# A change to a kernel

A Trainium2 kernel in raw Bass. Each change is traced through the code before it is run; then its result is given, and at the end why.

## The inputs

From the reference program:

~~~python
kernel_name = 'mk_xattn_seq_d2_seqx_r4_5fe2f9'
~~~

The reference program's inputs, by name, type and shape:

~~~text
x: float32 [32, 256, 256]
ctx_1024: float32 [32, 120, 256]
L0_xattn_Wq: float32 [256, 256]
L0_xattn_bq: float32 [256]
L0_xattn_Wk: float32 [256, 256]
L0_xattn_bk: float32 [256]
L0_xattn_Wv: float32 [256, 256]
L0_xattn_bv: float32 [256]
L0_xattn_Wo: float32 [256, 256]
L0_xattn_bo: float32 [256]
L0_xattn_W1: float32 [256, 1024]
L0_xattn_b1: float32 [1024]
L0_xattn_W2: float32 [1024, 256]
L0_xattn_b2: float32 [256]
L0_xattn_ln_q_g: float32 [256]
L0_xattn_ln_q_b: float32 [256]
L0_xattn_ln_ff_g: float32 [256]
L0_xattn_ln_ff_b: float32 [256]
L1_xattn_gamma: float32 [256]
L1_xattn_beta: float32 [256]
~~~

## The kernel

This version passes the check below. Parts that the changes do not touch are left out, as marked.

~~~python
from collections import namedtuple
from contextlib import ExitStack
import concourse.bass as bass
from concourse import mybir
F32 = mybir.dt.float32
F32R = mybir.dt.float32r
ALU = mybir.AluOpType
ACT = mybir.ActivationFunctionType
AX = mybir.AxisListType
Batch = namedtuple("Batch", "half slot")
def number(b):
    return 2 * b.half + b.slot
def done(b, per=1, k=None):
    return per * number(b) + (per if k is None else k)
def wait(eng, sem, count):
    if not isinstance(count, int) or count > 0:
        eng.wait_ge(sem, count)
def build(nc, x, ctx, Wq, bq, Wk, bk, Wv, bv, Wo, bo, W1, b1, W2, b2,
          ln_q_g, ln_q_b, ln_ff_g, ln_ff_b, gamma, beta, out):
    P = 128
    B, LQ, D = x.shape
    LK = ctx.shape[1]
    FF = W1.shape[1]
    H = 16
    DH = D // H
    QT = LQ // P
    KD = D // P
    PAIRS = H // 2
    NU = FF // (2 * P)
    BANK = 512
    VW = 32
    KVW = D + 2
    PARTS = 3
    LN_EPS = 1e-5
    Z_EPS = 1e-6
    SCALE = float(DH) ** -0.5
    assert QT == 2 and KD == 2 and B % 2 == 0 and B >= 8 and QT * D == BANK and SCALE == 0.25
    es = ExitStack()
    with es:
        def sb(name, shape, dt=F32):
            return es.enter_context(nc.sbuf_tensor(name, shape, dt))
        def sem(name):
            return es.enter_context(nc.semaphore(name))
        wq_hi, wq_lo = sb("wq_hi", [P, KD, D], F32R), sb("wq_lo", [P, KD, D], F32R)
        wk_hi, wk_lo = sb("wk_hi", [P, KD, D], F32R), sb("wk_lo", [P, KD, D], F32R)
        wv_hi, wv_lo = sb("wv_hi", [P, KD, D], F32R), sb("wv_lo", [P, KD, D], F32R)
        wo_hi, wo_lo = sb("wo_hi", [P, KD, D], F32R), sb("wo_lo", [P, KD, D], F32R)
        w1_hi, w1_lo = sb("w1_hi", [P, KD, FF], F32R), sb("w1_lo", [P, KD, FF], F32R)
        w2_hi, w2_lo = sb("w2_hi", [P, FF // P, D], F32R), sb("w2_lo", [P, FF // P, D], F32R)
        cols = sb("cols", [P, 7, KD])
        bq_sum, bq_col = sb("bq_sum", [P, KD]), sb("bq_col", [P, KD])
        b1_stat = sb("b1_stat", [P, FF], F32R)
        ones = sb("ones", [P, LQ])
        ones_r = sb("ones_r", [P, LQ], F32R)
        bv_wide = sb("bv_wide", [P, KD, P])
        bo_all, b2_all = sb("bo_all", [P, D]), sb("b2_all", [P, D])
        gamma_all, beta_all = sb("gamma_all", [P, D]), sb("beta_all", [P, D])
        ident = sb("ident", [P, P])
        minus_half = sb("minus_half", [P, QT])
# ... lines 60 to 72 left out
        k_stack = sb("k_stack", [P, 2, PAIRS, LK], F32R)
        v_aug = sb("v_aug", [LK, 2, H, VW])
# ... lines 75 to 83 left out
        c_hi, c_lo = sb("c_hi", [LK, KVW], F32R), sb("c_lo", [LK, KVW], F32R)
# ... lines 85 to 98 left out
        wq_raw = hn
        rows = probs[0:1].rearrange("o h q -> o (h q)")[:, 0:4 * D + FF]
        b1_row = th[0:1].rearrange("o i n -> o (i n)")
        w1_in = act_f[:].rearrange("p u (i n) -> p (u i n)", i=2).rearrange("p (k n) -> p k n", k=KD)
        w2_in = x2_tiles[:].rearrange("p i t e -> p (i t e)").rearrange("p (c n) -> p c n", n=D)
        wqkvo_in = x3_tiles[:].rearrange("p i t e -> p (i t e)").rearrange("p (i k n) -> p i k n", i=4, k=KD)
        S = es.enter_context(nc.psum_tensor("S", [P, 4, BANK], F32))
        X = es.enter_context(nc.psum_tensor("X", [P, 4, BANK], F32))
        w_loaded, small_loaded = sem("w_loaded"), sem("small_loaded")
        passed, dve_consts, dve_setup, pe_setup, stacks_set, ident_set = (
            sem(n) for n in ("passed", "dve_consts", "dve_setup", "pe_setup", "stacks_set", "ident_set"))
        x_loaded = [sem(f"x_loaded{i}") for i in range(2)]
        c_loaded = [sem(f"c_loaded{i}") for i in range(2)]
        q_stacked, k_stacked, max_stacked, stored = (sem(n) for n in ("q_stacked", "k_stacked", "max_stacked", "stored"))
# ... lines 113 to 129 left out
            sem(n) for n in ("c_mined", "c_hid", "c_split", "x_bo_set", "var1", "rstd1", "var2", "rstd2", "x1_b2_set",
                             "a_split", "x2_mined", "var3", "rstd3"))
        mean_set, shift_set, y_set, yg_set, y_out_set = (sem(n) for n in ("mean_set", "shift_set", "y_set", "yg_set", "y_out_set"))
        W_COUNT, SMALL_COUNT, SETUP_STEPS = 16 * 6, 16 * 14, 7
        block = es.enter_context(nc.Block())
        def periods(eng, period):
            def line(n):
                return [Batch(m // 2, m % 2) if 0 <= m < B else None for m in (n + 1, n, n - 1, n - 2, n - 3)]
            for n in range(-1, 4):
                period(eng, *line(n))
            with eng.Fori(0, B // 2 - 3) as j:
                period(eng, Batch(j + 2, 1), Batch(j + 2, 0), Batch(j + 1, 1), Batch(j + 1, 0), Batch(j, 1))
                period(eng, Batch(j + 3, 0), Batch(j + 2, 1), Batch(j + 2, 0), Batch(j + 1, 1), Batch(j + 1, 0))
            for n in range(B - 2, B + 3):
                period(eng, *line(n))
        def settled(eng):
            eng.sem_inc(passed)
        def is_first(b):
            return isinstance(b.half, int) and b == Batch(0, 0)
        @block.sync
        def _(sp):
            def load(b):
                for sem_ in (x_bo_set, cT_ps, k_phi_set, c_split):
                    wait(sp, sem_, number(b) - 1)
                sp.dma_start(xs[:, b.slot], x[bass.ds(number(b), 1)].rearrange("b (t p) d -> p (b t) d", p=P)
                             ).then_inc(x_loaded[b.slot], 16)
                sp.dma_start(cs[:, b.slot], ctx[bass.ds(number(b), 1)].rearrange("b k d -> k (b d)")
                             ).then_inc(c_loaded[b.slot], 16)
            load(Batch(0, 0))
            load(Batch(0, 1))
            for i, v in enumerate((bq, bk)):
                for g in range(KD):
                    sp.dma_start(cols[:, i, g:g + 1], v[g * P:(g + 1) * P].rearrange("(j r o) -> r j o", r=2 * DH, o=1),
                                 allow_slow_non_contiguous=True).then_inc(small_loaded, 16)
            for i, v in ((2, bv), (3, ln_q_g), (4, ln_q_b), (5, ln_ff_g), (6, ln_ff_b)):
                sp.dma_start(cols[:, i], v.rearrange("(k p) -> p k", p=P), allow_slow_non_contiguous=True).then_inc(small_loaded, 16)
            for i, v in enumerate((bo, b2, gamma, beta)):
                sp.dma_start(rows[:, i * D:(i + 1) * D], v.rearrange("(a d) -> a d", a=1)).then_inc(small_loaded, 16)
            sp.dma_start(rows[:, 4 * D:], b1.rearrange("(a d) -> a d", a=1)).then_inc(small_loaded, 16)
            for i, w in enumerate((Wq, Wk, Wv, Wo)):
                sp.dma_start(wqkvo_in[:, i], w.rearrange("(k p) n -> p k n", p=P)).then_inc(w_loaded, 16)
            sp.dma_start(w1_in, W1.rearrange("(k p) n -> p k n", p=P)).then_inc(w_loaded, 16)
            sp.dma_start(w2_in, W2.rearrange("(k p) n -> p k n", p=P)).then_inc(w_loaded, 16)
            def store(d):
                sp.wait_ge(y_out_set, done(d))
                sp.dma_start(out[bass.ds(number(d), 1)].rearrange("b (t p) d -> p (b t) d", p=P), y_out
                             ).then_inc(stored, 16)
            def period(sp, g, f, a, d, e):
                if g is not None and not (isinstance(g.half, int) and g.half == 0):
                    load(g)
                if a is not None:
                    sp.wait_ge(maxT_set, done(a))
                    sp.dma_start(q_stack[96:100].bitcast(F32), max_T[:].bitcast(F32)).then_inc(max_stacked, 16)
                if f is not None:
                    if is_first(f):
                        sp.wait_ge(stacks_set, 6)
                    if a is not None:
                        sp.wait_ge(st_ps, done(a, PAIRS))
                        settled(sp)
                    sp.wait_ge(k_split, done(f))
                    settled(sp)
                    for part, src in enumerate((k_hi, k_lo, k_hi)):
                        for ab in range(2):
                            r = 32 * part + DH * ab
                            sp.dma_start(k_stack[r:r + DH, ab].bitcast(F32), src[64 * ab:64 * ab + 64].bitcast(F32)
                                         ).then_inc(k_stacked, 16)
                    sp.wait_ge(q_split, done(f))
                    for part, src in enumerate((q_hi, q_hi, q_lo)):
                        sp.dma_start(q_stack[32 * part:32 * part + 32].bitcast(F32), src[:].bitcast(F32)
                                     ).then_inc(q_stacked, 16)
                if e is not None:
                    store(e)
            periods(sp, period)
            sp.wait_ge(stored, 16 * B)
        K_DMAS, Q_DMAS = PARTS * 2, PARTS
        @block.tensor
        def _(pe):
            def split_mm(out_, stat, mov, n):
                parts = [(c, s, m) for c in range(n) for s, m in ((0, 1), (1, 0), (0, 0))]
                for i, (c, s, m) in enumerate(parts):
                    last = nc.tensor.matmul(out_, stat(c, s), mov(c, m), start=(i == 0), stop=(i == len(parts) - 1))
                return last
            pe.wait_ge(w_loaded, W_COUNT)
            pe.wait_ge(small_loaded, SMALL_COUNT)
            pe.wait_ge(dve_consts, 4)
            for m in range(KD):
                for k in range(KD):
                    last = nc.tensor.matmul(X[:, 0, m:m + 1], wq_raw[:, k, m * P:(m + 1) * P], cols[:, 4, k:k + 1],
                                            start=(k == 0), stop=(k == KD - 1))
            last.then_inc(pe_setup, 1)
            for n in range(FF // BANK):
                for k in range(KD):
                    last = nc.tensor.matmul(S[0:1, n, :], cols[:, 6, k:k + 1], w1_in[:, k, n * BANK:(n + 1) * BANK],
                                            start=(k == 0), stop=(k == KD - 1))
            last.then_inc(pe_setup, 1)
            for k in range(KD):
                nc.tensor.matmul(X[:, 1, 0:D], bv_wide[:, k], wqkvo_in[:, 3, k], start=(k == 0), stop=False)
            nc.tensor.matmul(X[:, 1, 0:D], ones[0:1, 0:P], rows[:, 0:D], start=False, stop=True).then_inc(pe_setup, 1)
            for i in range(1, 4):
                bank = (X[:, 2, 0:D], X[:, 2, D:2 * D], X[:, 3, 0:D])[i - 1]
                last = nc.tensor.matmul(bank, ones[0:1, 0:P], rows[:, i * D:(i + 1) * D], start=True, stop=True)
            last.then_inc(pe_setup, 1)
            pe.wait_ge(ident_set, 2)
            pe.wait_ge(dve_setup, SETUP_STEPS)
            pe.wait_ge(stacks_set, 6)
            def rows_to_columns(out_, src):
                for k in range(KD):
                    for t in range(QT):
                        last = nc.tensor.transpose(out_[:, k * LQ + t * P:k * LQ + (t + 1) * P],
                                                   src[:, t, k * P:(k + 1) * P], ident[:])
                return last
# ... lines 241 to 248 left out
            def attention_rows(d):
                pe.wait_ge(aug_set, done(d, 2))
                pe.wait_ge(probs_set, done(d, PAIRS))
                for t in range(QT):
                    for G in range(H // 4):
                        last = nc.tensor.transpose(S[:, t, G * P:(G + 1) * P], aug[:, G, t * P:(t + 1) * P], ident[:])
                last.then_inc(aug_ps, 1)
            def q_phi_columns(e, d):
                pe.wait_ge(q_phi_set, done(e))
                if d is not None:
                    pe.wait_ge(maxT_set, done(d))
                rows_to_columns(X[:, 1], q_phi).then_inc(qpT_ps, 1)
            def project_v(f, d):
                pe.wait_ge(cT_split, done(f))
                if d is not None:
                    pe.wait_ge(aug_set, done(d, 2))
                split_mm(X[0:LK, 3, 0:D], lambda c, s: (cT_hi, cT_lo)[s][:, c],
                         lambda c, m: (wv_hi, wv_lo)[m][:, c], KD).then_inc(v_ps, 1)
# ... lines 267 to 274 left out
            def attention_columns(d, f, e):
                pe.wait_ge(cn_set, done(d))
                if f is not None:
                    pe.wait_ge(cT_split, done(f))
                elif e is not None:
                    pe.wait_ge(x2_set, done(e))
                rows_to_columns(X[:, 0], cn).then_inc(cnT_ps, 1)
# ... lines 282 to 308 left out
            def project_o(d):
                pe.wait_ge(cnT_split, done(d))
                for t in range(QT):
                    last = split_mm(X[:, 0, t * D:(t + 1) * D], lambda c, s: (cnT_hi, cnT_lo)[s][:, c, t * P:(t + 1) * P],
                                    lambda c, m: (wo_hi, wo_lo)[m][:, c], KD)
                last.then_inc(wo_ps, 1)
            def x_columns(f):
                pe.wait_ge(xn_set, done(f))
                pe.wait_ge(v_copied, done(f))
                rows_to_columns(X[:, 3], xn).then_inc(xT_ps, 1)
# ... lines 319 to 331 left out
            def project_q(f):
                pe.wait_ge(xT_split, done(f))
                for g in range(KD):
                    last = split_mm(X[:, 3, g * LQ:(g + 1) * LQ],
                                    lambda c, s: (wq_hi, wq_lo)[s][:, c, g * P:(g + 1) * P],
                                    lambda c, m: (xT_hi, xT_lo)[m][:, c], KD)
                last.then_inc(q_ps, 1)
            def hidden_columns(d):
                pe.wait_ge(hn_set, done(d))
                rows_to_columns(X[:, 0], hn).then_inc(hT_ps, 1)
# ... lines 342 to 361 left out
            def max_columns(a):
                pe.wait_ge(max_split, done(a))
                pe.wait_ge(kv_split, done(a, KD, 1))
                for t in range(QT):
                    last = nc.tensor.transpose(X[0:4 * PAIRS, 1, t * P:(t + 1) * P], max_parts[:, t].bitcast(F32), ident[:])
                last.then_inc(maxT_ps, 1)
# ... lines 368 to 379 left out
            def scores_T(a, p):
                if p == 0:
                    pe.wait_ge(max_stacked, 16 * done(a))
                    pe.wait_ge(max_set, done(a, 2 * QT))
                if p >= 4:
                    pe.wait_ge(probs_set, done(a, PAIRS, p - 3))
                for ab in range(2):
                    last = nc.tensor.matmul(S[0:LK, p % 4, ab * LQ:(ab + 1) * LQ], k_stack[0:100, ab, p],
                                            q_stack[0:100, p], start=True, stop=True)
                last.then_inc(st_ps, 1)
            def attend(a, d, f, G):
                pe.wait_ge(probs_set, done(a, PAIRS, 2 * G + 2))
                if G == 0:
                    pe.wait_ge(v_copied, done(a))
                    if d is not None:
                        pe.wait_ge(act_set, done(d, NU))
                    elif f is not None:
                        pe.wait_ge(q_split, done(f))
                        pe.wait_ge(kv_split, done(a, KD))
                for c in range(4):
                    h = 4 * G + c
                    last = nc.tensor.matmul(X[32 * c:32 * c + VW, 2 + G // 2, (G % 2) * LQ:(G % 2 + 1) * LQ],
                                            v_aug[:, a.slot, h], probs[:, h], start=True, stop=True)
                if G % 2 == 1:
                    last.then_inc(pv_ps, 1)
            def period(pe, g, f, a, d, e):
                if f is not None:
                    context_columns(f, e)
                if e is not None:
                    q_phi_columns(e, d)
                if d is not None:
                    attention_rows(d)
                if f is not None:
                    project_v(f, d)
                    project_k(f, a, d, e)
                if d is not None:
                    attention_columns(d, f, e)
                if e is not None:
                    linear_attention(e, d)
                if d is not None:
                    project_o(d)
                if f is not None:
                    x_columns(f)
                if a is not None:
                    linear_state(a, f, d, e)
                    scores(a, d, e, 0, 0)
                    scores(a, d, e, 0, 1)
                if f is not None:
                    project_q(f)
                if d is not None:
                    hidden_columns(d)
                if a is not None:
                    scores(a, d, e, 1, 0)
                if d is not None:
                    ffn_up(d, f, a, 0, 0)
                    ffn_up(d, f, a, 0, 1)
                if a is not None:
                    scores(a, d, e, 1, 1)
                if d is not None:
                    for u in range(1, NU - 1):
                        ffn_up(d, f, a, u, 0)
                        ffn_up(d, f, a, u, 1)
                    ffn_up(d, f, a, NU - 1, 0)
                if a is not None:
                    max_columns(a)
                if d is not None:
                    ffn_up(d, f, a, NU - 1, 1)
                    ffn_down(d, 0)
                    ffn_down(d, 1)
                if a is not None:
                    for p in range(4):
                        scores_T(a, p)
                if d is not None:
                    ffn_down(d, 2)
                if a is not None:
                    scores_T(a, 4)
                    scores_T(a, 5)
                if d is not None:
                    ffn_down(d, 3)
                if a is not None:
                    scores_T(a, 6)
                    scores_T(a, 7)
                    for G in range(H // 4):
                        attend(a, d, f, G)
            periods(pe, period)
        @block.scalar
        def _(act):
            def columns_hi(dst, bank):
                return nc.scalar.copy(dst[:], X[:, bank].rearrange("p (k q) -> p k q", k=KD))
            def period(act, g, f, a, d, e):
                def copy_attention(i):
                    act.wait_ge(pv_ps, done(d, 2, i + 1))
                    nc.scalar.copy(aug[:, 2 * i:2 * i + 2], X[:, 2 + i].rearrange("p (g q) -> p g q", g=2)
                                   ).then_inc(aug_set, 1)
# ... lines 474 to 531 left out
                def hidden_hi(u):
                    act.wait_ge(act_set, done(d, NU, u + 1))
                    if u == 0:
                        wait(act, f2_ps, number(d))
                    nc.scalar.copy(a_hi[:, u], act_f[:, u]).then_inc(a_hid, 1)
                def gate(u):
                    act.wait_ge(f1_ps, done(d, NU, u + 1))
                    wait(act, act_set, done(d, NU, u - 1))
                    nc.scalar.activation(th[:, u % 2], X[:, 2 + u % 2], ACT.Tanh, scale=0.5).then_inc(th_set, 1)
                if d is not None:
                    for u in range(NU):
# ... lines 543 to 547 left out
                        act.wait_ge(st_ps, done(a, PAIRS, p + 1))
                        nc.scalar.activation(probs[:, 2 * p:2 * p + 2], S[0:LK, p % 4].rearrange("k (h q) -> k h q", h=2),
                                             ACT.Exp).then_inc(probs_set, 1)
            act.wait_ge(dve_setup, SETUP_STEPS)
            act.wait_ge(stacks_set, 6)
            act.wait_ge(small_loaded, SMALL_COUNT)
            periods(act, period)
        @block.vector
        def _(dve):
            V = nc.vector
            V.memset(ones[:], 1.0).then_inc(dve_consts, 1)
            dve.wait_ge(dve_consts, 1)
            dve.wait_ge(small_loaded, SMALL_COUNT)
            for k in range(KD):
                last = V.tensor_scalar(bv_wide[:, k], ones[:, 0:P], cols[:, 2, k:k + 1], None, ALU.mult)
            last.then_inc(dve_consts, 1)
            V.memset(minus_half[:], -0.5).then_inc(dve_consts, 1)
            def chunks(w, order):
                return [w[:, k].rearrange(order, g=KD, r=2 * DH) for k in range(KD)]
            raw, permuted = "p (g j r) -> p g r j", "p (g r j) -> p g r j"
            dve.wait_ge(w_loaded, W_COUNT)
            for dst, src in zip(chunks(wq_raw, permuted), chunks(wqkvo_in[:, 0], raw)):
                last = V.tensor_copy(dst, src)
            last.then_inc(dve_consts, 1)
            V.memset(k_stack[:].bitcast(F32), 0.0).then_inc(stacks_set, 1)
            V.memset(v_aug[:], 0.0).then_inc(stacks_set, 1)
            V.tensor_copy(ones_r[:], ones[:])
            dve.wait_ge(stacks_set, 2)
            V.memset(v_aug[:, :, :, DH:DH + 1], 1.0).then_inc(stacks_set, 1)
            V.memset(k_stack[96:98, 0].bitcast(F32), 1.0).then_inc(stacks_set, 1)
            V.memset(k_stack[96:100, 1].bitcast(F32), 1.0).then_inc(stacks_set, 1)
            dve.wait_ge(stacks_set, 5)
            V.memset(k_stack[96:98, 1].bitcast(F32), 0.0).then_inc(stacks_set, 1)
            V.memset(c_hi[:, D:D + 1].bitcast(F32), 1.0)
            V.memset(c_hi[:, D + 1:KVW].bitcast(F32), 0.0)
            V.memset(c_lo[:, D:KVW].bitcast(F32), 0.0)
            V.memset(b1_stat[:].bitcast(F32), 0.0).then_inc(dve_setup, 1)
            dve.wait_ge(dve_consts, 4)
            dve.wait_ge(pe_setup, 2)
            for k in range(KD):
                V.tensor_scalar(wq_raw[:, k], wq_raw[:, k], cols[:, 3, k:k + 1], SCALE, ALU.mult, ALU.mult)
                V.tensor_scalar(w1_in[:, k], w1_in[:, k], cols[:, 5, k:k + 1], None, ALU.mult)
            V.tensor_scalar(w2_in, w2_in, 0.5, None, ALU.mult).then_inc(dve_setup, 1)
            for dst, src in zip(chunks(wk_hi, permuted), chunks(wqkvo_in[:, 1], raw)):
                V.tensor_copy(dst, src)
            V.tensor_copy(wv_hi[:], wqkvo_in[:, 2])
            V.tensor_copy(wo_hi[:], wqkvo_in[:, 3]).then_inc(dve_setup, 1)
            dve.wait_ge(dve_setup, 3)
            V.tensor_copy(wq_hi[:], wq_raw[:])
            V.tensor_copy(w1_hi[:], w1_in)
            V.tensor_copy(w2_hi[:], w2_in).then_inc(dve_setup, 1)
            for dst, src, hi in zip(chunks(wk_lo, permuted), chunks(wqkvo_in[:, 1], raw), chunks(wk_hi, permuted)):
                V.tensor_tensor(dst, src, hi.bitcast(F32), ALU.subtract)
            V.tensor_tensor(wv_lo[:], wqkvo_in[:, 2], wv_hi[:].bitcast(F32), ALU.subtract)
            V.tensor_tensor(wo_lo[:], wqkvo_in[:, 3], wo_hi[:].bitcast(F32), ALU.subtract)
            dve.wait_ge(dve_setup, 4)
            V.tensor_tensor(wq_lo[:], wq_raw[:], wq_hi[:].bitcast(F32), ALU.subtract)
            V.tensor_tensor(w1_lo[:], w1_in, w1_hi[:].bitcast(F32), ALU.subtract)
            V.tensor_tensor(w2_lo[:], w2_in, w2_hi[:].bitcast(F32), ALU.subtract)
            dve.wait_ge(pe_setup, 4)
            V.tensor_tensor(bq_sum[:], X[:, 0, 0:KD], cols[:, 0], ALU.add)
            V.tensor_tensor(b1_row, S[0:1, 0:FF // BANK].rearrange("p n f -> p (n f)"), rows[:, 4 * D:], ALU.add)
            V.tensor_copy(bo_all[:], X[:, 1, 0:D])
            V.tensor_copy(b2_all[:], X[:, 2, 0:D])
            V.tensor_copy(gamma_all[:], X[:, 2, D:2 * D])
            V.tensor_copy(beta_all[:], X[:, 3, 0:D]).then_inc(dve_setup, 1)
            dve.wait_ge(dve_setup, 5)
            V.tensor_scalar(bq_col[:], bq_sum[:], SCALE, None, ALU.mult)
            V.tensor_copy(b1_stat[0:1], b1_row).then_inc(dve_setup, 1)
            dve.wait_ge(dve_setup, 6)
            V.tensor_tensor(b1_stat[32:33], b1_row, b1_stat[0:1].bitcast(F32), ALU.subtract).then_inc(dve_setup, 1)
            def row_stats(i, src, stat_sem):
                for t in range(QT):
                    last = V.bn_stats(stats[:, i, t], src[:, t])
                last.then_inc(stat_sem, 1)
            def mean_variance(i, stat_sem, mv_sem, b):
                dve.wait_ge(stat_sem, done(b))
                settled(dve)
                for t in range(QT):
                    last = V.bn_aggr(mv[:, i, t], stats[:, i, t])
                last.then_inc(mv_sem, 1)
            def norm_apply(i, dst, src):
                for t in range(QT):
                    last = V.tensor_scalar(dst[:, t], src[:, t], mv[:, i, t, 0:1], rstd[:, i, t:t + 1],
                                           ALU.subtract, ALU.mult)
                return last
            def lo_part(dst, src, hi):
                return V.tensor_tensor(dst, src, hi.bitcast(F32), ALU.subtract)
            def bank(b):
                return X[:, b].rearrange("p (k q) -> p k q", k=KD)
            def flat(tile):
                return tile.rearrange("p t e -> p (t e)")
            def maxima(a, t, half):
                dve.wait_ge(s_ps, done(a, 2 * QT, 2 * t + half + 1))
                banks = slice(2 * half, 2 * half + 2)
                V.tensor_reduce(neg_max[:, t].rearrange("p (b h) -> p b h", b=4)[:, banks],
                                S[:, banks, 0:4 * LK].rearrange("p b (h k) -> p b h k", h=4),
                                axis=AX.X, op=ALU.max, negate=True).then_inc(max_set, 1)
            def hidden(d, u):
                dve.wait_ge(th_set, done(d, NU, u + 1))
                wait(dve, a_split, NU * number(d))
                V.scalar_tensor_tensor(out=act_f[:, u], in0=th[:, u % 2], scalar=1.0, in1=X[:, 2 + u % 2],
                                       op0=ALU.add, op1=ALU.mult).then_inc(act_set, 1)
# ... lines 651 to 791 left out
                    dve.wait_ge(rstd1, done(g))
                    wait(dve, xT_ps, number(g))
                    norm_apply(0, xn, xs[:, g.slot]).then_inc(xn_set, 1)
            periods(dve, period)
        @block.gpsimd
        def _(pool):
            G = nc.gpsimd
            G.memset(ident[:], 0.0).then_inc(ident_set, 1)
            pool.wait_ge(ident_set, 1)
            G.affine_select(out=ident[:], in_=ident[:], compare_op=ALU.not_equal, fill=1.0, base=0,
                            pattern=[[-1, P]], channel_multiplier=1).then_inc(ident_set, 1)
            pool.wait_ge(dve_setup, SETUP_STEPS)
            pool.wait_ge(dve_consts, 4)
            def inverse_deviation(i, mv_sem, var_sem, rstd_sem, b):
                pool.wait_ge(mv_sem, done(b))
                settled(pool)
                G.tensor_scalar(var_eps[:, i], mv[:, i, :, 1], 1.0, LN_EPS, ALU.mult, ALU.add).then_inc(var_sem, 1)
                pool.wait_ge(var_sem, done(b))
                G.tensor_tensor(rstd[:, i], var_eps[:, i], minus_half[:], ALU.pow).then_inc(rstd_sem, 1)
            def finish(d):
                inverse_deviation(2, mv3, var3, rstd3, d)
                pool.wait_ge(rstd3, done(d))
                G.tensor_tensor(mean_rstd[:], mv[:, 2, :, 0], rstd[:, 2], ALU.mult).then_inc(mean_set, 1)
                pool.wait_ge(mean_set, done(d))
                settled(pool)
                G.tensor_scalar(mean_shift[:], mean_rstd[:], -1.0, 0.0, ALU.mult, ALU.add).then_inc(shift_set, 1)
                pool.wait_ge(shift_set, done(d))
                settled(pool)
                for t in range(QT):
                    last = G.tensor_scalar(y[:, t], x3[:, t], rstd[:, 2, t:t + 1], mean_shift[:, t:t + 1],
                                           ALU.mult, ALU.add)
                last.then_inc(y_set, 1)
                pool.wait_ge(y_set, done(d))
                for t in range(QT):
                    last = G.tensor_tensor(yg[:, t], y[:, t], gamma_all[:], ALU.mult)
                last.then_inc(yg_set, 1)
                pool.wait_ge(yg_set, done(d))
                wait(pool, stored, 16 * number(d))
                for t in range(QT):
                    last = G.tensor_tensor(y_out[:, t], yg[:, t], beta_all[:], ALU.add)
                last.then_inc(y_out_set, 1)
            def period(pool, g, f, a, d, e):
                if f is not None:
                    pool.wait_ge(c_loaded[f.slot], 16 * (f.half + 1))
                    wait(pool, kv_ps, KD * number(f))
                    settled(pool)
                    G.tensor_scalar(c_hi[:, 0:D], cs[:, f.slot], 1.0, 0.0, ALU.mult, ALU.add).then_inc(c_hid, 1)
                    pool.wait_ge(c_hid, done(f))
                    G.tensor_tensor(c_lo[:, 0:D], cs[:, f.slot], c_hi[:, 0:D].bitcast(F32), ALU.subtract).then_inc(c_split, 1)
                if d is not None:
                    inverse_deviation(1, mv2, var2, rstd2, d)
                if a is not None:
                    pool.wait_ge(x_loaded[a.slot], 16 * (a.half + 1))
                    wait(pool, x1_set, number(a))
                    for t in range(QT):
                        last = G.tensor_tensor(x_bo[:, t], xs[:, a.slot, t], bo_all[:], ALU.add)
                    last.then_inc(x_bo_set, 1)
                if d is not None:
                    pool.wait_ge(x1_set, done(d))
                    wait(pool, x2_set, number(d))
                    for t in range(QT):
                        last = G.tensor_tensor(x1_b2[:, t], x1[:, t], b2_all[:], ALU.add)
                    last.then_inc(x1_b2_set, 1)
                    for u in range(NU):
                        pool.wait_ge(a_hid, done(d, NU, u + 1))
                        if u == 0:
                            wait(pool, f2_ps, number(d))
                        G.tensor_tensor(a_lo[:, u], act_f[:, u], a_hi[:, u].bitcast(F32), ALU.subtract).then_inc(a_split, 1)
                if g is not None:
                    inverse_deviation(0, mv1, var1, rstd1, g)
                if e is not None:
                    finish(e)
            periods(pool, period)
_INS = ['x', 'ctx_1024', 'L0_xattn_Wq', 'L0_xattn_bq', 'L0_xattn_Wk', 'L0_xattn_bk', 'L0_xattn_Wv', 'L0_xattn_bv',
        'L0_xattn_Wo', 'L0_xattn_bo', 'L0_xattn_W1', 'L0_xattn_b1', 'L0_xattn_W2', 'L0_xattn_b2', 'L0_xattn_ln_q_g',
        'L0_xattn_ln_q_b', 'L0_xattn_ln_ff_g', 'L0_xattn_ln_ff_b', 'L1_xattn_gamma', 'L1_xattn_beta']
def kernel(**inputs):
# ... lines 869 to 874 left out
    for name in _INS:
        a = _np.ascontiguousarray(inputs[name])
        arrays[f"in_{name}_dram"] = a
        args.append(nc.dram_tensor(f"in_{name}_dram", a.shape, _mybir.dt.from_np(a.dtype), kind="ExternalInput").ap())
    args.append(nc.dram_tensor("out_0_dram", inputs["x"].shape, _mybir.dt.float32, kind="ExternalOutput").ap())
# ... lines 880 to 883 left out
~~~

## The check

Each version is built for the chip and then run in the instruction-level simulator with its race detector on. The run must end, and the outputs must be finite and agree with the reference within bounds. A version can fail by a data race, a semaphore race, a deadlock, NaN or inf, wrong values, a read of memory that it has not written, or a refusal by the build. The simulator fills memory that was never written with NaN and refuses most reads of bytes that still belong to an earlier tile.

## Change 1, to the kernel above

~~~diff
--- before.py
+++ after.py
@@ -48,7 +48,7 @@
         w1_hi, w1_lo = sb("w1_hi", [P, KD, FF], F32R), sb("w1_lo", [P, KD, FF], F32R)
         w2_hi, w2_lo = sb("w2_hi", [P, FF // P, D], F32R), sb("w2_lo", [P, FF // P, D], F32R)
         cols = sb("cols", [P, 7, KD])
-        bq_sum, bq_col = sb("bq_sum", [P, KD]), sb("bq_col", [P, KD])
+        bq_sum, bq_col, q_gain = sb("bq_sum", [P, KD]), sb("bq_col", [P, KD]), sb("q_gain", [P, KD])
         b1_stat = sb("b1_stat", [P, FF], F32R)
         ones = sb("ones", [P, LQ])
         ones_r = sb("ones_r", [P, LQ], F32R)
@@ -104,9 +104,14 @@
         wqkvo_in = x3_tiles[:].rearrange("p i t e -> p (i t e)").rearrange("p (i k n) -> p i k n", i=4, k=KD)
         S = es.enter_context(nc.psum_tensor("S", [P, 4, BANK], F32))
         X = es.enter_context(nc.psum_tensor("X", [P, 4, BANK], F32))
-        w_loaded, small_loaded = sem("w_loaded"), sem("small_loaded")
-        passed, dve_consts, dve_setup, pe_setup, stacks_set, ident_set = (
-            sem(n) for n in ("passed", "dve_consts", "dve_setup", "pe_setup", "stacks_set", "ident_set"))
+        wq_loaded, wkv_loaded, small_loaded, dense_loaded, dense_small_loaded = (
+            sem(n) for n in ("wq_loaded", "wkv_loaded", "small_loaded", "dense_loaded", "dense_small_loaded"))
+        passed, ones_set, wq_ordered, fixed_set, ident_set = (
+            sem(n) for n in ("passed", "ones_set", "wq_ordered", "fixed_set", "ident_set"))
+        k_fixed = sem("k_fixed")
+        bq_ps, b1_ps, rows_ps, w_hid, dense_hid, gain_set, bq_set, proj_set = (
+            sem(n) for n in ("bq_ps", "b1_ps", "rows_ps", "w_hid", "dense_hid", "gain_set", "bq_set", "proj_set"))
+        bv_spread, b1_set, dense_set = (sem(n) for n in ("bv_spread", "b1_set", "dense_set"))
         x_loaded = [sem(f"x_loaded{i}") for i in range(2)]
         c_loaded = [sem(f"c_loaded{i}") for i in range(2)]
         q_stacked, k_stacked, max_stacked, stored = (sem(n) for n in ("q_stacked", "k_stacked", "max_stacked", "stored"))
@@ -130,18 +135,23 @@
             sem(n) for n in ("c_mined", "c_hid", "c_split", "x_bo_set", "var1", "rstd1", "var2", "rstd2", "x1_b2_set",
                              "a_split", "x2_mined", "var3", "rstd3"))
         mean_set, shift_set, y_set, yg_set, y_out_set = (sem(n) for n in ("mean_set", "shift_set", "y_set", "yg_set", "y_out_set"))
-        W_COUNT, SMALL_COUNT, SETUP_STEPS = 16 * 6, 16 * 14, 7
+        SMALL_COUNT, DENSE_SMALL_COUNT, FIXED_COUNT = 16 * 6, 16 * 8, 5
         block = es.enter_context(nc.Block())
-        def periods(eng, period):
+        def periods(eng, period, set_up_dense=None):
             def line(n):
                 return [Batch(m // 2, m % 2) if 0 <= m < B else None for m in (n + 1, n, n - 1, n - 2, n - 3)]
             for n in range(-1, 4):
                 period(eng, *line(n))
+                if n == 0 and set_up_dense is not None:
+                    set_up_dense()
             with eng.Fori(0, B // 2 - 3) as j:
                 period(eng, Batch(j + 2, 1), Batch(j + 2, 0), Batch(j + 1, 1), Batch(j + 1, 0), Batch(j, 1))
                 period(eng, Batch(j + 3, 0), Batch(j + 2, 1), Batch(j + 2, 0), Batch(j + 1, 1), Batch(j + 1, 0))
             for n in range(B - 2, B + 3):
                 period(eng, *line(n))
+        raw, permuted = "p (g j r) -> p g r j", "p (g r j) -> p g r j"
+        def chunks(w, order):
+            return [w[:, k].rearrange(order, g=KD, r=2 * DH) for k in range(KD)]
         def settled(eng):
             eng.sem_inc(passed)
         def is_first(b):
@@ -155,21 +165,29 @@
                              ).then_inc(x_loaded[b.slot], 16)
                 sp.dma_start(cs[:, b.slot], ctx[bass.ds(number(b), 1)].rearrange("b k d -> k (b d)")
                              ).then_inc(c_loaded[b.slot], 16)
+            def load_weight(dst, w, sem_):
+                sp.dma_start(dst, w.rearrange("(k p) n -> p k n", p=P)).then_inc(sem_, 16)
+            def load_columns(i, v, sem_):
+                sp.dma_start(cols[:, i], v.rearrange("(k p) -> p k", p=P), allow_slow_non_contiguous=True).then_inc(sem_, 16)
+            load_weight(wqkvo_in[:, 0], Wq, wq_loaded)
             load(Batch(0, 0))
-            load(Batch(0, 1))
+            load_columns(3, ln_q_g, small_loaded)
+            load_columns(4, ln_q_b, small_loaded)
+            load_weight(wqkvo_in[:, 1], Wk, wkv_loaded)
+            load_weight(wqkvo_in[:, 2], Wv, wkv_loaded)
             for i, v in enumerate((bq, bk)):
                 for g in range(KD):
                     sp.dma_start(cols[:, i, g:g + 1], v[g * P:(g + 1) * P].rearrange("(j r o) -> r j o", r=2 * DH, o=1),
                                  allow_slow_non_contiguous=True).then_inc(small_loaded, 16)
-            for i, v in ((2, bv), (3, ln_q_g), (4, ln_q_b), (5, ln_ff_g), (6, ln_ff_b)):
-                sp.dma_start(cols[:, i], v.rearrange("(k p) -> p k", p=P), allow_slow_non_contiguous=True).then_inc(small_loaded, 16)
-            for i, v in enumerate((bo, b2, gamma, beta)):
-                sp.dma_start(rows[:, i * D:(i + 1) * D], v.rearrange("(a d) -> a d", a=1)).then_inc(small_loaded, 16)
-            sp.dma_start(rows[:, 4 * D:], b1.rearrange("(a d) -> a d", a=1)).then_inc(small_loaded, 16)
-            for i, w in enumerate((Wq, Wk, Wv, Wo)):
-                sp.dma_start(wqkvo_in[:, i], w.rearrange("(k p) n -> p k n", p=P)).then_inc(w_loaded, 16)
-            sp.dma_start(w1_in, W1.rearrange("(k p) n -> p k n", p=P)).then_inc(w_loaded, 16)
-            sp.dma_start(w2_in, W2.rearrange("(k p) n -> p k n", p=P)).then_inc(w_loaded, 16)
+            load(Batch(0, 1))
+            load_weight(wqkvo_in[:, 3], Wo, dense_loaded)
+            load_weight(w1_in, W1, dense_loaded)
+            for i, v in ((2, bv), (5, ln_ff_g), (6, ln_ff_b)):
+                load_columns(i, v, dense_small_loaded)
+            for i, v in enumerate((bo, b2, gamma, beta, b1)):
+                n = v.shape[0]
+                sp.dma_start(rows[:, i * D:i * D + n], v.rearrange("(a d) -> a d", a=1)).then_inc(dense_small_loaded, 16)
+            load_weight(w2_in, W2, dense_loaded)
             def store(d):
                 sp.wait_ge(y_out_set, done(d))
                 sp.dma_start(out[bass.ds(number(d), 1)].rearrange("b (t p) d -> p (b t) d", p=P), y_out
@@ -182,7 +200,7 @@
                     sp.dma_start(q_stack[96:100].bitcast(F32), max_T[:].bitcast(F32)).then_inc(max_stacked, 16)
                 if f is not None:
                     if is_first(f):
-                        sp.wait_ge(stacks_set, 6)
+                        sp.wait_ge(k_fixed, 3)
                     if a is not None:
                         sp.wait_ge(st_ps, done(a, PAIRS))
                         settled(sp)
@@ -209,29 +227,32 @@
                 for i, (c, s, m) in enumerate(parts):
                     last = nc.tensor.matmul(out_, stat(c, s), mov(c, m), start=(i == 0), stop=(i == len(parts) - 1))
                 return last
-            pe.wait_ge(w_loaded, W_COUNT)
+            pe.wait_ge(wq_ordered, 1)
             pe.wait_ge(small_loaded, SMALL_COUNT)
-            pe.wait_ge(dve_consts, 4)
             for m in range(KD):
                 for k in range(KD):
-                    last = nc.tensor.matmul(X[:, 0, m:m + 1], wq_raw[:, k, m * P:(m + 1) * P], cols[:, 4, k:k + 1],
+                    last = nc.tensor.matmul(S[:, 3, m:m + 1], wq_raw[:, k, m * P:(m + 1) * P], cols[:, 4, k:k + 1],
                                             start=(k == 0), stop=(k == KD - 1))
-            last.then_inc(pe_setup, 1)
-            for n in range(FF // BANK):
+            last.then_inc(bq_ps, 1)
+            pe.wait_ge(ident_set, 2)
+            pe.wait_ge(proj_set, 1)
+            def set_up_dense():
+                pe.wait_ge(dense_loaded, 16 * 3)
+                pe.wait_ge(dense_small_loaded, DENSE_SMALL_COUNT)
+                pe.wait_ge(bq_set, 2)
+                for n in range(FF // BANK):
+                    for k in range(KD):
+                        last = nc.tensor.matmul(S[0:1, n, :], cols[:, 6, k:k + 1], w1_in[:, k, n * BANK:(n + 1) * BANK],
+                                                start=(k == 0), stop=(k == KD - 1))
+                last.then_inc(b1_ps, 1)
+                pe.wait_ge(bv_spread, 1)
                 for k in range(KD):
-                    last = nc.tensor.matmul(S[0:1, n, :], cols[:, 6, k:k + 1], w1_in[:, k, n * BANK:(n + 1) * BANK],
-                                            start=(k == 0), stop=(k == KD - 1))
-            last.then_inc(pe_setup, 1)
-            for k in range(KD):
-                nc.tensor.matmul(X[:, 1, 0:D], bv_wide[:, k], wqkvo_in[:, 3, k], start=(k == 0), stop=False)
-            nc.tensor.matmul(X[:, 1, 0:D], ones[0:1, 0:P], rows[:, 0:D], start=False, stop=True).then_inc(pe_setup, 1)
-            for i in range(1, 4):
-                bank = (X[:, 2, 0:D], X[:, 2, D:2 * D], X[:, 3, 0:D])[i - 1]
-                last = nc.tensor.matmul(bank, ones[0:1, 0:P], rows[:, i * D:(i + 1) * D], start=True, stop=True)
-            last.then_inc(pe_setup, 1)
-            pe.wait_ge(ident_set, 2)
-            pe.wait_ge(dve_setup, SETUP_STEPS)
-            pe.wait_ge(stacks_set, 6)
+                    nc.tensor.matmul(S[:, 2, 0:D], bv_wide[:, k], wqkvo_in[:, 3, k], start=(k == 0), stop=False)
+                nc.tensor.matmul(S[:, 2, 0:D], ones[0:1, 0:P], rows[:, 0:D], start=False, stop=True)
+                for i, o in ((1, S[:, 2, D:2 * D]), (2, S[:, 3, 0:D]), (3, S[:, 3, D:2 * D])):
+                    last = nc.tensor.matmul(o, ones[0:1, 0:P], rows[:, i * D:(i + 1) * D], start=True, stop=True)
+                last.then_inc(rows_ps, 1)
+                pe.wait_ge(dense_set, 1)
             def rows_to_columns(out_, src):
                 for k in range(KD):
                     for t in range(QT):
@@ -461,7 +482,7 @@
                     scores_T(a, 7)
                     for G in range(H // 4):
                         attend(a, d, f, G)
-            periods(pe, period)
+            periods(pe, period, set_up_dense)
         @block.scalar
         def _(act):
             def columns_hi(dst, bank):
@@ -548,74 +569,88 @@
                         act.wait_ge(st_ps, done(a, PAIRS, p + 1))
                         nc.scalar.activation(probs[:, 2 * p:2 * p + 2], S[0:LK, p % 4].rearrange("k (h q) -> k h q", h=2),
                                              ACT.Exp).then_inc(probs_set, 1)
-            act.wait_ge(dve_setup, SETUP_STEPS)
-            act.wait_ge(stacks_set, 6)
+            act.wait_ge(wq_ordered, 1)
+            act.wait_ge(gain_set, 1)
+            for k in range(KD):
+                last = nc.scalar.activation(wq_hi[:, k], wq_raw[:, k], ACT.Identity, scale=q_gain[:, k:k + 1])
+            last.then_inc(w_hid, 1)
+            act.wait_ge(wkv_loaded, 16 * 2)
+            for dst, src in zip(chunks(wk_hi, permuted), chunks(wqkvo_in[:, 1], raw)):
+                last = nc.scalar.copy(dst, src)
+            last.then_inc(w_hid, 1)
+            nc.scalar.copy(wv_hi[:], wqkvo_in[:, 2]).then_inc(w_hid, 1)
+            act.wait_ge(bq_set, 2)
+            act.wait_ge(fixed_set, FIXED_COUNT)
             act.wait_ge(small_loaded, SMALL_COUNT)
-            periods(act, period)
+            def set_up_dense():
+                act.wait_ge(dense_loaded, 16 * 3)
+                act.wait_ge(dense_small_loaded, DENSE_SMALL_COUNT)
+                nc.scalar.copy(wo_hi[:], wqkvo_in[:, 3]).then_inc(dense_hid, 1)
+                for k in range(KD):
+                    nc.scalar.activation(w1_hi[:, k], w1_in[:, k], ACT.Identity, scale=cols[:, 5, k:k + 1]
+                                         ).then_inc(dense_hid, 1)
+                nc.scalar.activation(w2_hi[:], w2_in, ACT.Identity, scale=0.5).then_inc(dense_hid, 1)
+                act.wait_ge(dense_set, 1)
+            periods(act, period, set_up_dense)
         @block.vector
         def _(dve):
             V = nc.vector
-            V.memset(ones[:], 1.0).then_inc(dve_consts, 1)
-            dve.wait_ge(dve_consts, 1)
-            dve.wait_ge(small_loaded, SMALL_COUNT)
-            for k in range(KD):
-                last = V.tensor_scalar(bv_wide[:, k], ones[:, 0:P], cols[:, 2, k:k + 1], None, ALU.mult)
-            last.then_inc(dve_consts, 1)
-            V.memset(minus_half[:], -0.5).then_inc(dve_consts, 1)
-            def chunks(w, order):
-                return [w[:, k].rearrange(order, g=KD, r=2 * DH) for k in range(KD)]
-            raw, permuted = "p (g j r) -> p g r j", "p (g r j) -> p g r j"
-            dve.wait_ge(w_loaded, W_COUNT)
+            V.memset(ones[:], 1.0).then_inc(ones_set, 1)
+            dve.wait_ge(wq_loaded, 16)
             for dst, src in zip(chunks(wq_raw, permuted), chunks(wqkvo_in[:, 0], raw)):
                 last = V.tensor_copy(dst, src)
-            last.then_inc(dve_consts, 1)
-            V.memset(k_stack[:].bitcast(F32), 0.0).then_inc(stacks_set, 1)
-            V.memset(v_aug[:], 0.0).then_inc(stacks_set, 1)
-            V.tensor_copy(ones_r[:], ones[:])
-            dve.wait_ge(stacks_set, 2)
-            V.memset(v_aug[:, :, :, DH:DH + 1], 1.0).then_inc(stacks_set, 1)
-            V.memset(k_stack[96:98, 0].bitcast(F32), 1.0).then_inc(stacks_set, 1)
-            V.memset(k_stack[96:100, 1].bitcast(F32), 1.0).then_inc(stacks_set, 1)
-            dve.wait_ge(stacks_set, 5)
-            V.memset(k_stack[96:98, 1].bitcast(F32), 0.0).then_inc(stacks_set, 1)
-            V.memset(c_hi[:, D:D + 1].bitcast(F32), 1.0)
-            V.memset(c_hi[:, D + 1:KVW].bitcast(F32), 0.0)
-            V.memset(c_lo[:, D:KVW].bitcast(F32), 0.0)
-            V.memset(b1_stat[:].bitcast(F32), 0.0).then_inc(dve_setup, 1)
-            dve.wait_ge(dve_consts, 4)
-            dve.wait_ge(pe_setup, 2)
+            last.then_inc(wq_ordered, 1)
+            dve.wait_ge(small_loaded, SMALL_COUNT)
+            V.tensor_scalar(q_gain[:], cols[:, 3], SCALE, None, ALU.mult).then_inc(gain_set, 1)
+            dve.wait_ge(gain_set, 1)
+            dve.wait_ge(w_hid, 1)
             for k in range(KD):
-                V.tensor_scalar(wq_raw[:, k], wq_raw[:, k], cols[:, 3, k:k + 1], SCALE, ALU.mult, ALU.mult)
-                V.tensor_scalar(w1_in[:, k], w1_in[:, k], cols[:, 5, k:k + 1], None, ALU.mult)
-            V.tensor_scalar(w2_in, w2_in, 0.5, None, ALU.mult).then_inc(dve_setup, 1)
-            for dst, src in zip(chunks(wk_hi, permuted), chunks(wqkvo_in[:, 1], raw)):
-                V.tensor_copy(dst, src)
-            V.tensor_copy(wv_hi[:], wqkvo_in[:, 2])
-            V.tensor_copy(wo_hi[:], wqkvo_in[:, 3]).then_inc(dve_setup, 1)
-            dve.wait_ge(dve_setup, 3)
-            V.tensor_copy(wq_hi[:], wq_raw[:])
-            V.tensor_copy(w1_hi[:], w1_in)
-            V.tensor_copy(w2_hi[:], w2_in).then_inc(dve_setup, 1)
+                V.scalar_tensor_tensor(out=wq_lo[:, k], in0=wq_raw[:, k], scalar=q_gain[:, k:k + 1],
+                                       in1=wq_hi[:, k].bitcast(F32), op0=ALU.mult, op1=ALU.subtract)
+            dve.wait_ge(bq_ps, 1)
+            V.tensor_tensor(bq_sum[:], S[:, 3, 0:KD], cols[:, 0], ALU.add).then_inc(bq_set, 1)
+            dve.wait_ge(bq_set, 1)
+            V.tensor_scalar(bq_col[:], bq_sum[:], SCALE, None, ALU.mult).then_inc(bq_set, 1)
+            dve.wait_ge(wkv_loaded, 16 * 2)
+            dve.wait_ge(w_hid, 2)
             for dst, src, hi in zip(chunks(wk_lo, permuted), chunks(wqkvo_in[:, 1], raw), chunks(wk_hi, permuted)):
                 V.tensor_tensor(dst, src, hi.bitcast(F32), ALU.subtract)
-            V.tensor_tensor(wv_lo[:], wqkvo_in[:, 2], wv_hi[:].bitcast(F32), ALU.subtract)
-            V.tensor_tensor(wo_lo[:], wqkvo_in[:, 3], wo_hi[:].bitcast(F32), ALU.subtract)
-            dve.wait_ge(dve_setup, 4)
-            V.tensor_tensor(wq_lo[:], wq_raw[:], wq_hi[:].bitcast(F32), ALU.subtract)
-            V.tensor_tensor(w1_lo[:], w1_in, w1_hi[:].bitcast(F32), ALU.subtract)
-            V.tensor_tensor(w2_lo[:], w2_in, w2_hi[:].bitcast(F32), ALU.subtract)
-            dve.wait_ge(pe_setup, 4)
-            V.tensor_tensor(bq_sum[:], X[:, 0, 0:KD], cols[:, 0], ALU.add)
-            V.tensor_tensor(b1_row, S[0:1, 0:FF // BANK].rearrange("p n f -> p (n f)"), rows[:, 4 * D:], ALU.add)
-            V.tensor_copy(bo_all[:], X[:, 1, 0:D])
-            V.tensor_copy(b2_all[:], X[:, 2, 0:D])
-            V.tensor_copy(gamma_all[:], X[:, 2, D:2 * D])
-            V.tensor_copy(beta_all[:], X[:, 3, 0:D]).then_inc(dve_setup, 1)
-            dve.wait_ge(dve_setup, 5)
-            V.tensor_scalar(bq_col[:], bq_sum[:], SCALE, None, ALU.mult)
-            V.tensor_copy(b1_stat[0:1], b1_row).then_inc(dve_setup, 1)
-            dve.wait_ge(dve_setup, 6)
-            V.tensor_tensor(b1_stat[32:33], b1_row, b1_stat[0:1].bitcast(F32), ALU.subtract).then_inc(dve_setup, 1)
+            dve.wait_ge(w_hid, 3)
+            V.tensor_tensor(wv_lo[:], wqkvo_in[:, 2], wv_hi[:].bitcast(F32), ALU.subtract).then_inc(proj_set, 1)
+            dve.wait_ge(fixed_set, 1)
+            V.memset(k_stack[96:98, 0].bitcast(F32), 1.0).then_inc(k_fixed, 1)
+            V.memset(k_stack[96:100, 1].bitcast(F32), 1.0).then_inc(k_fixed, 1)
+            dve.wait_ge(k_fixed, 2)
+            V.memset(k_stack[96:98, 1].bitcast(F32), 0.0).then_inc(k_fixed, 1)
+            def set_up_dense():
+                dve.wait_ge(dense_small_loaded, DENSE_SMALL_COUNT)
+                for k in range(KD):
+                    last = V.tensor_scalar(bv_wide[:, k], ones[:, 0:P], cols[:, 2, k:k + 1], None, ALU.mult)
+                last.then_inc(bv_spread, 1)
+                V.tensor_copy(ones_r[:], ones[:])
+                dve.wait_ge(dense_loaded, 16 * 3)
+                dve.wait_ge(dense_hid, 1)
+                V.tensor_tensor(wo_lo[:], wqkvo_in[:, 3], wo_hi[:].bitcast(F32), ALU.subtract)
+                dve.wait_ge(b1_ps, 1)
+                V.tensor_tensor(b1_row, S[0:1, 0:FF // BANK].rearrange("p n f -> p (n f)"), rows[:, 4 * D:], ALU.add
+                                ).then_inc(b1_set, 1)
+                for k in range(KD):
+                    dve.wait_ge(dense_hid, 2 + k)
+                    V.scalar_tensor_tensor(out=w1_lo[:, k], in0=w1_in[:, k], scalar=cols[:, 5, k:k + 1],
+                                           in1=w1_hi[:, k].bitcast(F32), op0=ALU.mult, op1=ALU.subtract)
+                dve.wait_ge(b1_set, 1)
+                dve.wait_ge(fixed_set, FIXED_COUNT)
+                V.tensor_copy(b1_stat[0:1], b1_row).then_inc(b1_set, 1)
+                dve.wait_ge(b1_set, 2)
+                V.tensor_tensor(b1_stat[32:33], b1_row, b1_stat[0:1].bitcast(F32), ALU.subtract)
+                dve.wait_ge(dense_hid, 4)
+                V.scalar_tensor_tensor(out=w2_lo[:], in0=w2_in, scalar=0.5, in1=w2_hi[:].bitcast(F32), op0=ALU.mult,
+                                       op1=ALU.subtract)
+                dve.wait_ge(rows_ps, 1)
+                V.tensor_copy(bo_all[:], S[:, 2, 0:D])
+                V.tensor_copy(b2_all[:], S[:, 2, D:2 * D])
+                V.tensor_copy(gamma_all[:], S[:, 3, 0:D])
+                V.tensor_copy(beta_all[:], S[:, 3, D:2 * D]).then_inc(dense_set, 1)
             def row_stats(i, src, stat_sem):
                 for t in range(QT):
                     last = V.bn_stats(stats[:, i, t], src[:, t])
@@ -792,7 +827,7 @@
                     dve.wait_ge(rstd1, done(g))
                     wait(dve, xT_ps, number(g))
                     norm_apply(0, xn, xs[:, g.slot]).then_inc(xn_set, 1)
-            periods(dve, period)
+            periods(dve, period, set_up_dense)
         @block.gpsimd
         def _(pool):
             G = nc.gpsimd
@@ -800,8 +835,17 @@
             pool.wait_ge(ident_set, 1)
             G.affine_select(out=ident[:], in_=ident[:], compare_op=ALU.not_equal, fill=1.0, base=0,
                             pattern=[[-1, P]], channel_multiplier=1).then_inc(ident_set, 1)
-            pool.wait_ge(dve_setup, SETUP_STEPS)
-            pool.wait_ge(dve_consts, 4)
+            G.memset(minus_half[:], -0.5)
+            G.memset(k_stack[:].bitcast(F32), 0.0).then_inc(fixed_set, 1)
+            G.memset(v_aug[:], 0.0).then_inc(fixed_set, 1)
+            pool.wait_ge(fixed_set, 2)
+            G.memset(v_aug[:, :, :, DH:DH + 1], 1.0).then_inc(fixed_set, 1)
+            G.memset(c_hi[:, D:D + 1].bitcast(F32), 1.0)
+            G.memset(c_hi[:, D + 1:KVW].bitcast(F32), 0.0)
+            G.memset(c_lo[:, D:KVW].bitcast(F32), 0.0).then_inc(fixed_set, 1)
+            G.memset(b1_stat[:].bitcast(F32), 0.0).then_inc(fixed_set, 1)
+            def set_up_dense():
+                pool.wait_ge(dense_set, 1)
             def inverse_deviation(i, mv_sem, var_sem, rstd_sem, b):
                 pool.wait_ge(mv_sem, done(b))
                 settled(pool)
@@ -861,7 +905,7 @@
                     inverse_deviation(0, mv1, var1, rstd1, g)
                 if e is not None:
                     finish(e)
-            periods(pool, period)
+            periods(pool, period, set_up_dense)
 _INS = ['x', 'ctx_1024', 'L0_xattn_Wq', 'L0_xattn_bq', 'L0_xattn_Wk', 'L0_xattn_bk', 'L0_xattn_Wv', 'L0_xattn_bv',
         'L0_xattn_Wo', 'L0_xattn_bo', 'L0_xattn_W1', 'L0_xattn_b1', 'L0_xattn_W2', 'L0_xattn_b2', 'L0_xattn_ln_q_g',
         'L0_xattn_ln_q_b', 'L0_xattn_ln_ff_g', 'L0_xattn_ln_ff_b', 'L1_xattn_gamma', 'L1_xattn_beta']
~~~

### Trace

1. Hunks in diff order.
   - SBUF gains `q_gain` [P, KD], 8 bytes a partition.
   - The setup semaphores are replaced by about twenty narrower ones. Counts are 6, 8 and 5.
   - `periods` takes `set_up_dense`, called after the n = 0 period. `chunks` moves outward.
   - SP issues Wq, x0/ctx0, two columns, Wk, Wv, bq/bk, x1/ctx1, then Wo, W1, the dense small vectors and W2. `k_fixed` 3 replaces `stacks_set` 6.
   - TensorE puts the bq product in S bank 3 and the bo, b2, gamma and beta products in S instead of X.
   - ScalarE makes the hi parts of the weights. VectorE makes the lo parts, in two stages.
   - GpSimd takes over `minus_half`, `k_stack`, `v_aug`, the c tails and `b1_stat`.

2. Counts. `small_loaded`: 2 columns plus 2*KD = 4 pieces gives 6, so 96. `dense_small_loaded`: 3 columns plus 5 rows gives 8, so 128. `dense_loaded`: Wo, W1, W2 gives 48. `wkv_loaded`: 32. `fixed_set`: k_stack, v_aug, the v_aug column, c_lo, b1_stat gives 5. The Trainium skill's DMA page says an intermediate count tells nothing about which bytes landed; every wait on these shared semaphores is for the full total, so none can be met by a partial mixture.

3. When does dense setup run? `line(-1)` gives g = batch 0 only. `line(0)` gives g = 1, f = 0. `line(1)` is the first with a, `line(2)` the first with d, `line(3)` the first with e. So dense setup lies between the first f and the first a.

4. Aliases during periods -1 and 0. `rows` is in `probs`, written by Exp for a. `b1_row` is in `th` and `w1_in` in `act_f`, both written for d. `wq_raw` is `hn`, used for d. `w2_in` and `wqkvo_in` lie in `x2_tiles` and `x3_tiles`, whose subdivision is left out; the printed names x2 and x3 belong to e. Whether another view of them is used earlier is not shown.
   Overwriting later: ScalarE waits `dense_set` 1 before its n = 1 period, and GpSimd and TensorE do too. `dense_set` rides on the last VectorE copy, which follows `rows_ps`, `b1_ps` and `dense_hid` 4, so all readers of the staged weights are finished.

5. Early projection chain. VectorE waits `wq_loaded` 16, permutes into `wq_raw`, increments `wq_ordered`. TensorE multiplies unscaled `wq_raw` by `cols[:, 4]`, as the old code did before its scaling. ScalarE waits `wq_ordered` and `gain_set`, writes `wq_hi` as wq*q_gain. VectorE waits `w_hid` 1, then `wq_lo` = wq_raw*q_gain - wq_hi. `wq_raw` is no longer changed in place, so TensorE reading beside ScalarE is read against read. SCALE is 0.25, exact, so the gain is the same number.
   `wk_lo` follows `w_hid` 2 and `wv_lo` follows `w_hid` 3; `proj_set` after them releases TensorE, and carries ScalarE's three increments with it.

6. Is `ones` read on VectorE without its semaphore? `ones_set` is never waited on. The Trainium skill's Vector page warns that same-engine order alone does not make a read safe. Between the memset and the `bv_wide` reads, VectorE waits `gain_set` 1, incremented by a later VectorE instruction, and `w_hid`, behind `wq_ordered`. The memset lies before both increments on an in-order engine, so `dve.wait_ge(gain_set, 1)` closes it. TensorE reads `ones` after `bv_spread`.

7. Who sees `bq_col` complete? ScalarE waits `bq_set` 2. A VectorE reader in the q stage would come after `q_ps`, and TensorE issued that after `proj_set`, a VectorE increment later than `bq_col`. No gap remains there.

8. `minus_half` moved to GpSimd with no increment. `pool.wait_ge(fixed_set, 2)` follows two later memsets, each of which every core starts only after its share of the first. The pow reads the same partitions, so no other core's bytes are involved.

9. `k_stack`. GpSimd zeroes it (`fixed_set` 1); VectorE waits that, sets rows 96..99, waits `k_fixed` 2, clears rows 96..97 of half 1, giving 3. SP waits 3 before the first stacking DMA. TensorE's scores come at n = 1, after `dense_set`. The tail rows are ordered.

10. `v_aug` in period 0: who writes the values is left out. If ScalarE, it waited `fixed_set` 5. If VectorE, it follows `v_ps`, which needs `cT_split`; the printed `columns_hi` puts hi copies of column banks on ScalarE, though which bank serves c is left out. The constants and the copied values are probably ordered either way.
    The c tails: TensorE reads `c_hi` in linear_state at n = 1, after `dense_set`, and VectorE waited `fixed_set` 5 before that.

11. PSUM in dense setup. `act_f` viewed as KD*FF and `th` as FF = 2*BANK give FF = 1024, so b1 uses S banks 0 and 1, rows 0. The row products use banks 2 and 3. VectorE reads banks 0 and 1 after `b1_ps`, while TensorE may write banks 2 and 3: disjoint banks. VectorE reads 2 and 3 after `rows_ps`. The earlier bq read of bank 3 is over, by `pe.wait_ge(bq_set, 2)`.
    Zero regions: in bank 2 the bo group stops before the b2 group starts with its flag; the flag clears bits, not data. Bank 3 holds two single matmuls. Sums survive. The printed period-0 work of TensorE uses X; project_k and context_columns are partly unseen.

12. Could dense setup deadlock? VectorE: `bv_spread`, then `dense_hid` 1, `b1_ps`, `dense_hid` 2 and 3, `b1_set`, `dense_hid` 4, `rows_ps`. ScalarE produces all four `dense_hid` from DMAs alone. TensorE needs DMAs, `bq_set` and `bv_spread`, which VectorE issues first. GpSimd only waits. SP issues every setup DMA before its periods; its load in period 1 needs `x_bo_set` 1, from GpSimd after `dense_set`, which needs no later SP work. No cycle.

13. Values. b1 uses unscaled w1 and `ln_ff_b`, as before; `w1_hi` takes column 5 as scale, `w2_hi` takes 0.5. `b1_row` lands before `b1_stat[0:1]` by `b1_set` 1, and row 32 after `b1_set` 2; the GpSimd zeroing is behind `fixed_set` 5. bo gets bv through `bv_wide` and unscaled Wo. gamma and beta are row indices 2 and 3. Names match columns.

14. Operand legality. `scalar_tensor_tensor` has two SBUF inputs starting at partition 0 and one pointer scalar there. GpSimd touches only SBUF. ScalarE writes F32R as its copies already do. The b1 read takes one PSUM input. All fit the rules.

15. Weighing. No fault was found on the printed lines. The riskiest access is the staged weights surviving in aliased tiles while periods -1 and 0 run; later overwrites are held by `wait_ge(dense_set, 1)` on ScalarE, TensorE and GpSimd. The remaining doubt is the unseen view list of the tiles and the unseen period parts. The forecast is a pass.

Verdict before the run: it passes the check (chance of passing: 77 in 100).

### Result

The version passed the check.

## Why change 1 passed

A near version failed with a data race:

~~~text
RaceCondition: Serialization hazard (Pool instruction with Q7 core 6 writing SBUF partitions 96-111 then Pool instruction with Q7 core 0 writing SBUF partitions 96-111): the earlier instruction is Pool instruction #11 and engine Pool is only synchronized with Pool instructions through #10 when the current instruction issues; two Q7 cores both reading, or both writing, the same 16 SBUF partitions at the same time can corrupt data and hang the Pool engine (seen on trn2 hardware). Make the Pool engine wait for the earlier instruction's completion before it issues the current one.
Earlier instruction:
[cut]
~~~

From that version to this one (the hunks that bear on the fault; 2 others are left out):

~~~diff
--- before.py
+++ after.py
@@ -200,5 +201,5 @@
                 if f is not None:
                     if is_first(f):
-                        sp.wait_ge(fixed_set, FIXED_COUNT)
+                        sp.wait_ge(k_fixed, 3)
                     if a is not None:
                         sp.wait_ge(st_ps, done(a, PAIRS))
@@ -617,4 +618,9 @@
             dve.wait_ge(w_hid, 3)
             V.tensor_tensor(wv_lo[:], wqkvo_in[:, 2], wv_hi[:].bitcast(F32), ALU.subtract).then_inc(proj_set, 1)
+            dve.wait_ge(fixed_set, 1)
+            V.memset(k_stack[96:98, 0].bitcast(F32), 1.0).then_inc(k_fixed, 1)
+            V.memset(k_stack[96:100, 1].bitcast(F32), 1.0).then_inc(k_fixed, 1)
+            dve.wait_ge(k_fixed, 2)
+            V.memset(k_stack[96:98, 1].bitcast(F32), 0.0).then_inc(k_fixed, 1)
             def set_up_dense():
                 dve.wait_ge(dense_small_loaded, DENSE_SMALL_COUNT)
@@ -835,8 +841,4 @@
             pool.wait_ge(fixed_set, 2)
             G.memset(v_aug[:, :, :, DH:DH + 1], 1.0).then_inc(fixed_set, 1)
-            G.memset(k_stack[96:98, 0].bitcast(F32), 1.0).then_inc(fixed_set, 1)
-            G.memset(k_stack[96:100, 1].bitcast(F32), 1.0).then_inc(fixed_set, 1)
-            pool.wait_ge(fixed_set, 5)
-            G.memset(k_stack[96:98, 1].bitcast(F32), 0.0).then_inc(fixed_set, 1)
             G.memset(c_hi[:, D:D + 1].bitcast(F32), 1.0)
             G.memset(c_hi[:, D + 1:KVW].bitcast(F32), 0.0)
~~~

The easiest place to break is the constant rows of `k_stack` once zeroing moves to GpSimd. In the near version that engine also ran `G.memset(k_stack[96:98, 0].bitcast(F32), 1.0)` directly after `G.memset(v_aug[:, :, :, DH:DH + 1], 1.0)`, with no wait between.

Cores are counted from an operand's start partition. A memset starting at 0 gives partitions 96-111 to core 6; one starting at 96 gives them to core 0. The message names exactly that: core 6, then core 0, both writing 96-111. The v_aug column memset is likely the earlier instruction, because `pool.wait_ge(fixed_set, 2)` already covers the two before it. The tensors differ, so the rule concerns partitions and cores, not bytes. It comes from the message; the GPSIMD page of the Trainium skill supplies the cause, that consecutive Pool instructions are no barrier between cores.

In this version every printed Pool setup memset starts at partition 0, so each core keeps its own partitions. VectorE writes rows 96 to 99: `dve.wait_ge(fixed_set, 1)` puts them after the zeroing, `dve.wait_ge(k_fixed, 2)` orders the overlapping clear, and `sp.wait_ge(k_fixed, 3)` holds the first stacking DMA. The kernel before the change also wrote them on VectorE. A run on the chip: not run.

The trace in hindsight. The forecast was right. Step 9 comes nearest the deciding place: it orders the zeroing, the rows and the stacking DMA by `fixed_set` and `k_fixed`. It never asks which Q7 cores serve a Pool operand starting at 96; step 8 considers cores only for `minus_half`.

Step 14 is false in "one pointer scalar there": the `w2_lo` instruction takes the immediate `scalar=0.5`; only the `wq_lo` and `w1_lo` instructions take a pointer scalar. Step 2's "every wait on these shared semaphores is for the full total" holds for the DMA semaphores only: `fixed_set`, which that step also lists, is waited for at 1 and at 2 as well as at 5. The other steps' counts recompute correctly.

Step 10 guesses who fills `v_aug`. Steps 4 and 11 rest on left-out lines for the tile views and period 0's other work. The pass settles those doubts for the simulator only.

To carry over. When setup writes move to GpSimd, check each pair of neighbouring Pool instructions for different start partitions: two cores can then serve the same 16 partitions even in different tensors, and need a wait on the earlier instruction's completion.
